# A change to a kernel

A Trainium2 kernel in raw Bass. Each change is traced through the code before it is run; then its result is given, and at the end why.

## The inputs

The reference program's inputs, by name, type and shape:

~~~text
x: float32 [32, 128, 128]
ctx_1024: float32 [32, 77, 128]
mask_BxSxS2_ik0: int32 [32, 128, 77]
mask_1x1xSxS2_ik0: int32 [1, 1, 128, 77]
L0_xattn_Wq: float32 [128, 1024]
L0_xattn_Wk: float32 [128, 1024]
L0_xattn_Wv: float32 [128, 1024]
L0_xattn_Wo: float32 [1024, 128]
L0_ffn_kernel: float32 [128, 128]
L0_ffn_bias: float32 [128]
L0_ffn_a: float32 [128, 16]
L0_ffn_b: float32 [16, 128]
L1_xattn_Wq_w: float32 [128, 128]
L1_xattn_Wq_b: float32 [128]
L1_xattn_Wk_w: float32 [128, 128]
L1_xattn_Wk_b: float32 [128]
L1_xattn_Wv_w: float32 [128, 128]
L1_xattn_Wv_b: float32 [128]
L1_xattn_Wo_w: float32 [128, 128]
L1_xattn_Wo_b: float32 [128]
L1_ffn_w_gate: float32 [512, 128]
L1_ffn_w_up: float32 [512, 128]
L1_ffn_w_down: float32 [128, 512]
~~~

## The kernel

This version passes the check below. Parts that the changes do not touch are left out, as marked.

~~~python
import math
from contextlib import ExitStack
import numpy as np
import concourse.bass as bass
from concourse import mybir
ALU = mybir.AluOpType
ACT = mybir.ActivationFunctionType
F32 = mybir.dt.float32
BF16 = mybir.dt.bfloat16
F32R = mybir.dt.float32r
I32 = mybir.dt.int32
AX = mybir.AxisListType.X
R_ADD = bass.bass_isa.ReduceOp.add
R_MAX = bass.bass_isa.ReduceOp.max
B, S, D, KL = 32, 128, 128, 77
PAIRS = B // 2
# ... lines 17 to 19 left out
FF = 512
# ... lines 21 to 28 left out
def constants():
# ... lines 30 to 48 left out
    rows = np.arange(128)
    blk = (rows[:, None] // DK1 % 8 == np.arange(8)[None, :]).astype(np.float32)
    half = (rows[:, None] // 64 == np.arange(2)[None, :]).astype(np.float32)
    eighth = ((rows[:, None] // RPAD == np.arange(8)[None, :]) & (rows[:, None] % RPAD < KR)).astype(np.float32)
    return {
        "c_rope": rope, "c_id": np.eye(128, dtype=np.float32), "c_idb": bits(np.eye(128)),
        "c_fold0": bits(fold0), "c_fold1": bits(fold1),
        "c_blocks": np.concatenate([blk, half, eighth], 1),
# ... lines 57 to 64 left out
class Steps:
    def __init__(self, engine, sem):
        self.engine, self.sem, self.n, self.base = engine, sem, 0, 0
# ... lines 68 to 70 left out
    def wait(self):
        self.engine.wait_ge(self.sem, self.base + self.n)
# ... lines 73 to 75 left out
    def enter(self, i, first, per):
        self.before, self.per = self.n, per
        self.base, self.n = i * per + (self.before - first * per), 0
    def leave(self, turns):
        assert self.n == self.per, (self.n, self.per)
        self.base, self.n = 0, self.before + self.per * turns
# ... lines 82 to 103 left out
class FfnWeights:
# ... lines 105 to 132 left out
    def turn(self, pe, bank):
        tensor, ident = self.nc.tensor, self.t["ident"]
        pe.wait_ge(self.row_max, 1)
        tensor.transpose(bank[:, 0:D], self.w_max[:].broadcast_to([D, D]), ident[:])
        tensor.transpose(bank[0:16, D:2 * D], self.t["f0"]["lora_a"][:], ident[:]).then_inc(self.turned, 1)
# ... lines 138 to 141 left out
class Layer1Start:
# ... lines 143 to 180 left out
    def rows(self, dve, steps, p):
        dve.wait_ge(self.rstd_ready, p + 1)
        dve.wait_ge(self.turned, p)
        for j in range(2):
            last = self.nc.vector.tensor_scalar(self.xhat[:, j, :], self.t["x"][:, 2 * p + j, :], self.mv[:, j, 0:1],
                                                self.rstd[:, j:j + 1], ALU.subtract, ALU.mult)
            if j == 0:
                steps.did(last)
        last.then_inc(self.xhat_ready, 1)
    def bias(self, pool, p, bias, ready):
        pool.wait_ge(*ready)
        pool.wait_ge(self.xhat_ready, p + 1)
        rows = self.t["x"][:, bass.ds(2 * p, 2), :]
        self.nc.gpsimd.tensor_tensor(rows, rows, bias[:].broadcast_to([S, 2, D]), ALU.add).then_inc(self.bias_added, 1)
class LastFfnFront:
    G = 4
    def __init__(self, nc, ctx, t):
        sb = lambda name, shape, dt: ctx.enter_context(nc.sbuf_tensor("f1_" + name, shape, dt))
        sem = lambda name: ctx.enter_context(nc.semaphore("f1_" + name))
        G, NC = self.G, FF // 128
# ... lines 201 to 206 left out
        self.st6, self.mv = sb("st6", [S, G, 6], F32), sb("mv", [S, G, 2], F32)
        self.var, self.rstd = sb("var", [S, G], F32), sb("rstd", [S, G, 1], F32)
        self.xhat = sb("xhat", [S, G, D], F32)
        self.x_max, self.step, self.x_scale = sb("x_max", [S, G], F32), sb("step", [S, G], F32), sb("x_scale", [S, G, 1], F32)
        self.x_step, self.g_step, self.u_step = (sb(n, [S, B], F32) for n in ("x_step", "g_step", "u_step"))
        self.xt = sb("xt", [S, G, D], F32)
        self.magic_set, self.w_sums, self.w_means, self.means_read, self.w_quant, self.w_turned, self.w_ready = (
            sem(n) for n in ("magic_set", "w_sums", "w_means", "means_read", "w_quant", "w_turned", "w_ready"))
        self.stats_ready, self.rstd_ready, self.scale_ready, self.xt_ready, self.x_turned, self.xqT_ready, self.steps_ready = (
            sem(n) for n in ("stats_ready", "rstd_ready", "scale_ready", "xt_ready", "x_turned", "xqT_ready", "steps_ready"))
# ... lines 217 to 247 left out
    def turn_weight(self, pe, n, bank):
        pe.wait_ge(self.w_quant, n + 1)
        pe.wait_ge(self.w_ready, n)
        for c in range(FF // 128):
            last = self.nc.tensor.transpose(bank[:].bitcast(BF16)[:, 128 * c:128 * c + 128], self.w_q[n][:, c, :],
                                            self.t["identb"][:])
        last.then_inc(self.w_turned, 1)
    def copy_weight(self, act, n, bank):
        act.wait_ge(self.w_turned, n + 1)
        self.nc.scalar.copy(self.wT[n][:], bank[:].bitcast(BF16)[:, 0:FF].rearrange("p (c d) -> p c d", d=128)).then_inc(
            self.w_ready, 1)
    def gather(self, steps, g, some):
        for j in some:
            steps.did(self.nc.vector.bn_stats(self.st6[:, j, :], self.t["x"][:, self.G * g + j, :]))
    def aggregate(self, steps):
        vector = self.nc.vector
        steps.wait()
        steps.did(vector.memset(self.var[:], EPS))
        for j in range(self.G):
            steps.did(vector.bn_aggr(self.mv[:, j, :], self.st6[:, j, :]))
    def variances(self, steps):
        vector = self.nc.vector
        steps.wait()
        vector.tensor_scalar(self.var[:], self.mv[:, :, 1], EPS, None, ALU.add).then_inc(self.stats_ready, 1)
    def inverse_deviation(self, pool, g):
        pool.wait_ge(self.stats_ready, g + 1)
        self.nc.gpsimd.tensor_tensor(self.rstd[:, :, 0], self.var[:], self.t["minus_half"][:, 0:self.G], ALU.pow).then_inc(
# ... lines 275 to 280 stand in the diff
    def row_maxima(self, steps):
        steps.wait()
        steps.did(self.nc.vector.tensor_reduce(self.x_max[:], self.xhat[:], AX, ALU.max, apply_absolute_value=True))
    def row_steps(self, steps, g):
        vector = self.nc.vector
        steps.wait()
        steps.link(vector.tensor_scalar(self.step[:], self.x_max[:], 1e-5, 1.0 / 127.0, ALU.max, ALU.mult))
        vector.reciprocal(self.x_scale[:, :, 0], self.step[:]).then_inc(self.scale_ready, 1)
        steps.did(vector.tensor_copy(self.x_step[:, bass.ds(self.G * g, self.G)], self.step[:]))
    def weighted_steps(self, steps, lo, hi):
        vector, part = self.nc.vector, slice(lo, hi)
        steps.wait()
        vector.tensor_scalar(self.g_step[:, part], self.x_step[:, part], self.w_mean[:, 0:1], None, ALU.mult)
        vector.tensor_scalar(self.u_step[:, part], self.x_step[:, part], self.w_mean[:, 1:2], None,
                             ALU.mult).then_inc(self.steps_ready, 1)
    def round_rows(self, act, g):
        act.wait_ge(self.scale_ready, g + 1)
        for j in range(self.G):
            last = self.nc.scalar.activation(self.xt[:, j, :], self.xhat[:, j, :], ACT.Identity, bias=self.plus_magic[:, 0, :],
                                             scale=self.x_scale[:, j, :])
        last.then_inc(self.xt_ready, 1)
    def rows(self, pe, g, bank):
        pe.wait_ge(self.xt_ready, g + 1)
        for j in range(self.G):
            last = self.nc.tensor.transpose(bank[:, S * j:S * j + S], self.xt[:, j, :], self.t["ident"][:])
        last.then_inc(self.x_turned, 1)
    def rows_in(self, act, g, bank):
        act.wait_ge(self.x_turned, g + 1)
        self.nc.scalar.activation(self.xqT[:, bass.ds(self.G * g, self.G), :], bank[:].rearrange("p (j s) -> p j s", s=S),
                                  ACT.Identity, bias=self.minus_magic[:, 0:1]).then_inc(self.xqT_ready, 1)
def layer0_attention(nc, ctx, t):
# ... lines 312 to 352 left out
    pa, ps, po = bank[0:2], bank[2:5], bank[5:8]
# ... lines 354 to 366 left out
    X_CHUNKS = 8
# ... lines 368 to 384 left out
    def pairs_loop(engine, slot, steps=None, per=0):
        for p in (0, 1):
            slot(2 * p, p, p % 2, 0, True)
            slot(2 * p + 1, p, p % 2, 1, True)
        with engine.Fori(1, PAIRS // 2 - 1) as i:
            if steps:
                steps.enter(i, 1, per)
            for half in range(2):
                p = 2 * i + half
                for j in range(2):
                    slot(4 * i + 2 * half + j, p, half, j, True)
        if steps:
            steps.leave(PAIRS // 2 - 2)
        for p in (PAIRS - 2, PAIRS - 1):
            for j in range(2):
                slot(2 * p + j, p, p % 2, j, p < PAIRS - 1)
    def more_pre(p):
        return not isinstance(p, int) or p + 2 < PAIRS
    def pair(p, n):
        return isinstance(p, int) and p == n
    def last_pair(p):
        return pair(p, PAIRS - 1)
    def a_count(p, task):
        return 6 * p + task[1] + 1 - task[0]
    def x_chunk(i):
        rows = slice(B // X_CHUNKS * i, B // X_CHUNKS * (i + 1))
        return x[:, rows, :], t["x_dram"][rows].rearrange("b s d -> s b d")
    def sync(sp, second):
# ... lines 413 to 425 left out
        def slot(b, p, P, j, more):
            if j == 0 and more:
                load_next(p, P)
        def load_next(p, P):
            if isinstance(p, int) and p + 2 >= PAIRS:
# ... lines 431 to 433 left out
        pairs_loop(sp, slot)
    def gpsimd(pool, second):
        steps = Steps(pool, pool_step)
# ... lines 437 to 466 left out
        def slot(b, p, P, j, more):
            if j == 0:
                if more:
                    for k in range(Q_GROUPS):
                        rope_turn(p + 1, 1 - P, k)
                if more_pre(p):
                    pre(p + 2)
            elif more:
                for k in range(2):
                    rope_keys(p + 1, 1 - P, k)
                if pair(p, PAIRS - 2):
                    t["start"].deviation(pool, 0)
        pairs_loop(pool, slot, steps, 12)
    def vector(dve, second):
        steps = Steps(dve, dve_step)
        def masks(p, P):
            dve.wait_ge(inputs_in[P], 32 * (p // 2) + 32 if isinstance(p, int) else (p - P) * 16 + 32)
# ... lines 484 to 507 left out
        def split_turned(p, P):
            dve.wait_ge(hi_ready, p + 1)
            nc.vector.tensor_tensor(xT_lo[:], pa[0][:, 0:2 * S], xT_hi[:].bitcast(F32), ALU.subtract).then_inc(a_free[0], 1)
            nc.vector.tensor_tensor(ctxT_lo[P][:], ctxT[:], ctxT_hi[P][:].bitcast(F32), ALU.subtract).then_inc(ctx_ready, 1)
        def rope_queries(p, P, k):
# ... lines 513 to 516 left out
            pv = pa[bk][:]
# ... lines 518 to 522 left out
        def rope_keys(p, P, k):
# ... lines 524 to 527 left out
            pv = pa[bk][:, 0:n * KL]
# ... lines 529 to 533 left out
        def rope_last_keys(p, P):
# ... lines 535 to 538 left out
            pv = pa[bk][:, 0:n * KL]
            view = lambda a: a[:, 0:n * KL].rearrange("p (n s) -> p n s", s=KL)
            steps.link(nc.vector.tensor_tensor(view(k_turned[0]), view(pa[bk]),
                                               rope[:, 3:4, 0:KL].broadcast_to([128, n, KL]), ALU.mult))
            steps.did(nc.vector.tensor_tensor(view(pa[bk]), view(pa[bk]),
# ... lines 544 to 548 left out
        def maxima(b, P, j):
            for m in range(3):
# ... lines 551 to 553 left out
                if m < 2:
                    rows = am[P][:, j, first:first + 2 * n - 1:2]
                else:
                    rows = am[P][:, j, first:first + 4].rearrange("p (i e) -> p e i", e=2)
                nc.vector.tensor_reduce(rows, ps[bk][:, 0:n * KL].rearrange("p (h k) -> p h k", k=KL),
# ... lines 559 to 598 left out
        def slot(b, p, P, j, more):
            first = isinstance(b, int) and b == 0
            if j == 0:
                if last_pair(p):
                    t["start"].rows(dve, steps, 0)
                    t["ffn_weights"].quantise(dve, steps, pa[0])
# ... lines 605 to 609 left out
                if last_pair(p):
                    t["ffn_weights"].add_lora(dve, steps, pa[0])
# ... lines 612 to 620 left out
                if more_pre(p):
                    statistics(p + 2)
                    masks(p + 2, P)
            else:
# ... lines 625 to 627 left out
                if more_pre(p):
# ... lines 629 to 637 left out
                if pair(p, PAIRS - 2):
# ... lines 639 to 641 left out
                if pair(p, PAIRS - 2):
                    t["ffn_weights"].row_maxima(dve)
                    t["start"].masks(dve, steps)
                if more_pre(p):
                    split_turned(p + 2, P)
        pairs_loop(dve, slot, steps, 46)
        next(second)
        residual(B - 1)
    def scalar(act, second):
        def transposed(p, P):
            act.wait_ge(a_full[0], a_count(p, TURN) + 1)
            nc.scalar.copy(ctxT[:], pa[0][:, 2 * S:2 * S + 2 * KL])
            nc.scalar.copy(ctxT_hi[P][:], pa[0][:, 2 * S:2 * S + 2 * KL])
            nc.scalar.copy(xT_hi[:], pa[0][:, 0:2 * S]).then_inc(hi_ready, 1)
        def values_in(p, P, v):
            bk = V_TASK[v][0]
            act.wait_ge(a_full[bk], a_count(p, V_TASK[v]) + 1)
            nc.scalar.copy(vs[P][:, v // 2, 8 * (v % 2):8 * (v % 2) + 8, 0:DK0],
                           pa[bk][0:KL, :].rearrange("p (h d) -> p h d", d=DK0)).then_inc(a_free[bk], 1)
# ... lines 661 to 701 left out
        def slot(b, p, P, j, more):
            first = isinstance(b, int) and b == 0
            if j == 0:
                exps(b, (0,))
                if not first:
                    turned_out(b - 1, 0)
                values_in(p, P, 3)
                exps(b, (1, 2, 3))
                if not first:
                    turned_out(b - 1, 1)
                if more:
                    cast_queries(p + 1, 1 - P, 0)
                    values_in(p + 1, 1 - P, 0)
                if last_pair(p):
                    next(second)
                fold_in(b + 1)
                if more:
                    cast_queries(p + 1, 1 - P, 1)
                    cast_queries(p + 1, 1 - P, 2)
            else:
                exps(b, (0, 1))
                turned_out(b - 1, 0)
                turned_out(b - 1, 1)
                exps(b, (2, 3))
                if more:
                    cast_queries(p + 1, 1 - P, 3)
                    for k in range(3):
                        cast_keys(p + 1, 1 - P, k)
                    values_in(p + 1, 1 - P, 1)
                    values_in(p + 1, 1 - P, 2)
                if more_pre(p):
                    transposed(p + 2, P)
                if more:
                    fold_in(b + 1)
                if last_pair(p):
                    next(second)
        pairs_loop(act, slot)
        turned_out(B - 1, 0)
        turned_out(B - 1, 1)
    def tensor(pe, second):
        def transposes(p, P):
            pe.wait_ge(xhat_ready, p + 1)
            pe.wait_ge(a_free[0], a_count(p, TURN))
            for j in range(2):
                nc.tensor.transpose(pa[0][:, j * S:(j + 1) * S], xhat[:, j, :], t["ident"][:])
            for j in range(2):
                last = nc.tensor.transpose(pa[0][:, 2 * S + j * KL:2 * S + (j + 1) * KL], ctx_in[P][:, j, :],
# ... lines 749 to 754 left out
        def project_queries(p, ks):
            for k in ks:
# ... lines 757 to 760 left out
                for i in range(2):
                    cols = slice(256 * k + 128 * i, 256 * k + 128 * i + 128)
                    last = split_product(pa[bk][:, 256 * i:256 * i + 256], wq_hi[:, cols], wq_lo[:, cols], xT_hi[:], xT_lo[:])
                last.then_inc(a_full[bk], 1)
        def project_keys(p, k):
# ... lines 766 to 768 left out
            for i in range(hi - lo):
                last = nc.tensor.matmul(pa[bk][:, 2 * KL * i:2 * KL * i + 2 * KL],
                                        wk[:, 128 * (lo + i):128 * (lo + i) + 128], ctxT[:], start=True, stop=True)
            last.then_inc(a_full[bk], 1)
        def project_values(p, P, v):
# ... lines 774 to 776 left out
            rows, cols = slice(KL * (v // 2), KL * (v // 2) + KL), slice(512 * (v % 2), 512 * (v % 2) + 512)
            split_product(pa[bk][0:KL, :], ctxT_hi[P][:, rows], ctxT_lo[P][:, rows], wv_hi[:, cols],
# ... lines 779 to 802 left out
        def scores(b, P, j, half):
            pair = (2 * half, 2 * half + 1)
            for g in pair:
                pe.wait_ge(s_free[ST_BANK[g]], ST_COUNT[g](b))
            for i in range(4):
                for g in pair:
# ... lines 809 to 812 left out
            for g in pair:
# ... lines 814 to 817 left out
        def values(b, P, j, r):
            for g in PV_GROUPS[r]:
                pe.wait_ge(s_free[ST_BANK[g]], ST_COUNT[g](b) + 1)
            if r == 2 and not (isinstance(b, int) and b == 0):
                pe.wait_ge(out_added, b)
            for i, h in enumerate(PV_HEADS[r]):
                for rows in HALVES:
                    last = nc.tensor.matmul(po[r][rows, VW * i:VW * (i + 1)], probs[:, PROBS_SLOT[h], rows], vs[P][:, j, h, :],
# ... lines 826 to 862 left out
        def slot(b, p, P, j, more):
            first = isinstance(b, int) and b == 0
            if j == 0:
# ... lines 866 to 868 left out
                if last_pair(p):
                    pe.wait_ge(a_free[0], 6 * PAIRS)
                    t["ffn_weights"].turn(pe, pa[0])
# ... lines 872 to 879 left out
                if last_pair(p):
                    t["ffn_weights"].lora(pe, pa[0])
# ... lines 882 to 890 left out
            else:
# ... lines 892 to 914 left out
                if more_pre(p):
# ... lines 916 to 920 left out
        pairs_loop(pe, slot)
        next(second)
        out_projection(B - 1)
    return dict(sync=sync, gpsimd=gpsimd, vector=vector, scalar=scalar, tensor=tensor)
def layer1_attention(nc, ctx, t):
# ... lines 926 to 960 left out
    m_full, fold_ready, maxima_ready, half_done = sem("m_full"), sem("fold_ready"), sem("maxima_ready"), sem("half_done")
    vals_ready = sem("vals_ready")
    keys_ready, cast_done = [sem(f"keys_ready{j}") for j in range(2)], [sem(f"cast_done{j}") for j in range(2)]
    o_full, o_free = [sem(f"o_full{i}") for i in range(2)], [sem(f"o_free{i}") for i in range(2)]
    dve_step, pool_step = sem("dve_step"), sem("pool_step")
    t["second_free"] = o_free
    f_xT_ready, f_product, f_done = (sem(n) for n in ("f_xT_ready", "f_product", "f_done"))
    pa, pm, px, pr, ps, po = bank[0], bank[1], bank[2:4], bank[4], bank[5:7], bank[7]
    first_free, first_added = t["first_free"], t["first_added"]
    SCORES = (ps[0][:], ps[1][:], pr[:, 256:512])
    TURNED, PROJECTED = po[:, 256:256 + S], po[:, 384:384 + D]
    MAXIMA = px[0][:].bitcast(BF16)[0:FOLD, 0:S]
    HALVES = (slice(0, S // 2), slice(S // 2, S))
# ... lines 974 to 993 stand in the diff
        return isinstance(p, int) and p == n
    def spread(engine, P, j):
        engine.tensor_tensor(
            keys[P][:, j, 0:512].rearrange("p (h k) -> p h k", k=KM),
            k1[:, j:j + 1, 0:KM].broadcast_to([D, 8, KM]),
            BLK.rearrange("p (h a) -> p h a", a=1).broadcast_to([D, 8, KM]), ALU.mult)
        return engine.tensor_tensor(
            keys[P][:, j, 512:640].rearrange("p (h k) -> p h k", k=RPAD)[:, :, 0:KR],
# ... lines 1002 to 1014 stand in the diff
        sp.wait_ge(masks_ready, 1)
        load(0, 0)
        load(1, 1)
        pairs_loop(sp, slot)
        yield
    def gpsimd(pool, third):
        steps = Steps(pool, pool_step)
        pool.wait_ge(masks_ready, 1)
        pool.wait_ge(t["first_scores"][0], 4 * (B - 2))
        for i in range(2):
            nc.gpsimd.memset(keys[i][:, :, 512:].rearrange("p j (h k) -> p j h k", k=RPAD)[:, :, :, KR:], 0.0).then_inc(setup, 1)
        nc.gpsimd.memset(ctx8[:], 0.0).then_inc(setup, 1)
        pool.wait_ge(setup, 3)
# ... lines 1028 to 1036 left out
        def out_bias(p):
            pool.wait_ge(setup, 3)
            pool.wait_ge(xhat_ready, p + 1)
            rows = x[:, bass.ds(2 * p, 2), :]
            nc.gpsimd.tensor_tensor(rows, rows, bo[:].broadcast_to([S, 2, D]), ALU.add).then_inc(bias_added, 1)
# ... lines 1042 to 1052 left out
                last = nc.gpsimd.tensor_tensor(
                    vals[P][:, j, 1, :, 0:DK1].rearrange("p (r h) d -> p r h d", r=2),
                    vtmp[:, j, 1, :].rearrange("p (r h d) -> p r h d", r=2, d=DK1),
                    EIGHTH.rearrange("p (a h b) -> p a h b", a=1, b=1).broadcast_to([128, 2, 8, DK1]), ALU.mult)
                last.then_inc(vals_ready, 1)
        def ffn_bias(p):
            start.bias(pool, p, bias0, (setup, 3))
        front.magic(pool)
        ffn_bias(0)
        start.deviation(pool, 1)
        deviation(0)
        out_bias(0)
        ffn_bias(1)
        spread_keys(0, 0)
# ... lines 1067 to 1082 stand in the diff
                out_bias(p + 2)
        pairs_loop(pool, slot, steps, 4)
        yield
    def vector(dve, third):
        steps = Steps(dve, dve_step)
        def statistics(p):
            dve.wait_ge(fold_set, 1)
            dve.wait_ge(f_done, p + 1)
            for j in range(2):
                steps.did(nc.vector.bn_stats(st6[:, j, :], x[:, 2 * p + j, :]))
            steps.wait()
            steps.did(nc.vector.memset(var[:], EPS))
            for j in range(2):
                steps.did(nc.vector.bn_aggr(mv[:, j, :], st6[:, j, :]))
# ... lines 1097 to 1107 left out
        def queries(p, P):
            dve.wait_ge(k_ready, p + 1)
            nc.vector.scalar_tensor_tensor(q1[P][:], pa[:, 0:2 * S].rearrange("p (j s) -> p j s", s=S), bq[:, 0:1],
# ... lines 1111 to 1128 left out
        def ffn_residual(p):
            dve.wait_ge(f_product, p + 1)
            dve.wait_ge(start.bias_added, p + 1)
            rows = x[:, bass.ds(2 * p, 2), :]
            nc.vector.tensor_tensor(rows, pm[:, 0:2 * D].rearrange("p (j d) -> p j d", d=D), rows, ALU.add).then_inc(f_done, 1)
        dve.wait_ge(mask_turned, 1)
        steps.did(nc.vector.tensor_copy(fold[:], pm[:].bitcast(BF16)[0:FOLD, 0:S]))
        steps.did(nc.vector.tensor_copy(kept_all[:], pm[:, 128:128 + 2 * S].rearrange("p (j s) -> p j s", s=S)))
        nc.vector.tensor_tensor(bo[:, 0, :], pm[:, 384:384 + D], bo[:, 0, :], ALU.add).then_inc(fold_set, 1)
        steps.wait()
        yield
        start.statistics(steps, 1)
        ffn_residual(0)
        statistics(0)
        yield
        normalised_rows(0)
        start.rows(dve, steps, 1)
        yield
        ffn_residual(1)
        statistics(1)
        queries(0, 0)
        yield
# ... lines 1151 to 1157 stand in the diff
            if not first:
                normalise(b - 1)
            if j == 0 and more_pre(p):
                start.rows(dve, steps, p + 2)
            if j == 1 and more_pre(p):
                ffn_residual(p + 2)
                statistics(p + 2)
            if turn(P, j, g, 0):
                front.gather(steps, g, (0, 1, 2))
            if turn(P, j, g, 1):
                front.gather(steps, g, (3,))
                front.aggregate(steps)
            if turn(P, j, g, 2):
# ... lines 1171 to 1177 stand in the diff
            if pair(p, 1) and j == 0:
                front.weight_steps(dve, steps, pm)
            if pair(p, PAIRS - 2):
                front.quantise_weight(steps, j)
# ... lines 1182 to 1188 stand in the diff
                front.variances(steps)
            if not first:
                dve.wait_ge(bias_added, p + j)
                residual(b - 1)
            if j == 0 or more:
                maxima(b + 1)
            if j == 0 and more:
                queries(p + 1, 1 - P)
        pairs_loop(dve, slot, steps, 56)
        normalise(B - 1)
        next(third)
        residual(B - 1)
    def scalar(act, third):
        def transposed(p, P):
            act.wait_ge(a_turned, p + 1)
            nc.scalar.copy(xT[:], pa[:, 0:2 * S])
            nc.scalar.copy(ctxT[:], pa[:, 2 * S:2 * S + 2 * KL]).then_inc(turned_in, 1)
# ... lines 1206 to 1210 left out
        def keys_in(p):
            act.wait_ge(qk_full, p + 1)
            act.wait_ge(keys_ready[1], p)
            nc.scalar.activation(k1[:], pa[:, 2 * S:2 * S + 2 * KL].rearrange("p (j k) -> p j k", k=KL), ACT.Identity,
                                 bias=bk[:, 0:1]).then_inc(k_ready, 1)
        def values_in(p):
            act.wait_ge(values_full, p + 1)
            act.wait_ge(vals_ready, 2 * p)
            nc.scalar.copy(vtmp[:].rearrange("p j m d -> p (j m d)"), pa[:]).then_inc(vals_in, 1)
# ... lines 1220 to 1237 left out
        def ffn_turned(p):
            act.wait_ge(start.turned, p + 1)
            act.wait_ge(f_product, p)
            nc.scalar.copy(f_xT[:], pm[:, 0:2 * S].rearrange("p (j s) -> p j s", s=S)).then_inc(f_xT_ready, 1)
        act.wait_ge(setup, 3)
        act.wait_ge(fold_set, 1)
        ffn_turned(0)
        yield
        transposed(0, 0)
        ffn_turned(1)
        keys_in(0)
        repeat_context(0)
        cast_queries(0, 0)
        cast_keys(0, 0, 0)
# ... lines 1252 to 1258 stand in the diff
                transposed(p + 1, 1 - P)
            if j == 1 and more:
                cast_keys(p + 1, 1 - P, 0)
            if not first:
                turned_out(b - 1)
            exps(b)
            if j == 0:
                if more_pre(p):
                    ffn_turned(p + 2)
                if more:
                    keys_in(p + 1)
                    repeat_context(p + 1)
                    cast_queries(p + 1, 1 - P)
# ... lines 1272 to 1281 stand in the diff
                front.copy_weight(act, 1 + j, pa)
        act.wait_ge(front.magic_set, 2)
        pairs_loop(act, slot)
        next(third)
        turned_out(B - 1)
    def tensor(pe, third):
        def transposes(p, P):
            pe.wait_ge(xhat_ready, p + 1)
            pe.wait_ge(inputs_in[P], 16 * (p // 2) + 16 if isinstance(p, int) else (p - P) * 8 + 16)
            pe.wait_ge(vals_in, p)
            for j in range(2):
                nc.tensor.transpose(pa[:, j * S:(j + 1) * S], xhat[:, j, :], t["ident"][:])
            for j in range(2):
                last = nc.tensor.transpose(pa[:, 2 * S + j * KL:2 * S + (j + 1) * KL], ctx_in[P][:, j, :],
                                           t["ident"][0:KL, 0:KL])
            last.then_inc(a_turned, 1)
        def queries_keys(p):
            pe.wait_ge(turned_in, p + 1)
            nc.tensor.matmul(pa[:, 0:2 * S], wq[:], xT[:], start=True, stop=True)
            nc.tensor.matmul(pa[:, 2 * S:2 * S + 2 * KL], wk[:], ctxT[:], start=True, stop=True).then_inc(qk_full, 1)
        def values_rows(p):
            pe.wait_ge(q_ready, p + 1)
            pe.wait_ge(ctx_repeated, p + 1)
            for j in range(2):
                nc.tensor.matmul(pa[:, 2 * j * D:(2 * j + 1) * D], ctx2[:, j, :, :], wv[:], start=True, stop=True)
                last = nc.tensor.matmul(pa[:, (2 * j + 1) * D:(2 * j + 2) * D], ctx8[:, j, :, :], wv[:],
# ... lines 1308 to 1338 left out
        def scores(b, P, j):
            for g in (2, 1, 0):
                pe.wait_ge(s_free[g], b)
            def score(g, i, half, tile, first):
                return nc.tensor.matmul(SCORES[g][:, i * S:(i + 1) * S], keys[P][FEATURES[half], j, 128 * tile:128 * tile + 128],
                                        q1[P][FEATURES[half], j, :], start=first, stop=False, skip_group_check=True)
# ... lines 1345 to 1360 left out
        def values(b, p, P, j):
            pe.wait_ge(vals_ready, 2 * p + 2)
            pe.wait_ge(o_free[1], 2 * b)
            if isinstance(b, int) and b == 0:
                pe.wait_ge(first_added, B)
            N = DK1 + 1
            for tile in range(8):
                if tile % 4 == 0:
                    pe.wait_ge(s_free[tile // 4], b + 1)
                for rows in HALVES:
                    nc.tensor.matmul(po[rows, 2 * N * tile:2 * N * (tile + 1)], probs[:, tile, rows],
# ... lines 1372 to 1374 left out
            for r in range(2):
                for rows in HALVES:
                    last = nc.tensor.matmul(po[rows, 8 * N * r:8 * N * (r + 1)], probs[:, 8 + r, rows],
# ... lines 1378 to 1387 left out
        def ffn_turn(p):
            pe.wait_ge(start.xhat_ready, p + 1)
            pe.wait_ge(f_done, p)
            for j in range(2):
                last = nc.tensor.transpose(pm[:, j * S:(j + 1) * S], start.xhat[:, j, :], t["ident"][:])
            last.then_inc(start.turned, 1)
        def ffn_project(p):
            pe.wait_ge(f_xT_ready, p + 1)
            for j in range(2):
                last = nc.tensor.matmul(pm[:, j * D:(j + 1) * D], f_xT[:, j, :], w0[:], start=True, stop=True)
            last.then_inc(f_product, 1)
        pe.wait_ge(masks_ready, 1)
        pe.wait_ge(first_free[1], 6 * PAIRS)
        nc.tensor.transpose(pm[:].bitcast(BF16)[0:FOLD, 0:S], am[:], t["identb"][:])
        for j in range(2):
            nc.tensor.transpose(pm[:, 128 + j * S:128 + (j + 1) * S], kept_row[:], t["ident"][:])
        nc.tensor.matmul(pm[:, 384:384 + D], bv[:].broadcast_to([D, S]), wo[:], start=True, stop=True).then_inc(mask_turned, 1)
# ... lines 1405 to 1408 left out
        pe.wait_ge(ffn_ready, 1)
        ffn_project(0)
        yield
        pe.wait_ge(first_free[0], 6 * PAIRS)
        transposes(0, 0)
        ffn_turn(1)
        yield
        queries_keys(0)
        ffn_project(1)
        yield
        values_rows(0)
        yield
        pe.wait_ge(setup, 11)
# ... lines 1422 to 1428 stand in the diff
            scores(b, P, j)
            if not first:
                turn_out(b - 1)
            folds(b)
            if j == 0:
                score_maxima(b + 1, p, P, 1, first)
            elif more:
                score_maxima(b + 1, p + 1, 1 - P, 0, False)
            else:
                out_projection(b - 1)
            if pair(p, 1) and j == 0:
                pe.wait_ge(front.means_read, 1)
            if j == 0 and more_pre(p):
                ffn_turn(p + 2)
            if j == 0 and more:
                queries_keys(p + 1)
            if j == 1 and more:
                values_rows(p + 1)
            if pair(p, PAIRS - 2) and j == 1:
                front.turn_weight(pe, 0, pm)
            if pair(p, PAIRS - 1):
                front.turn_weight(pe, 1 + j, pa)
            values(b, p, P, j)
# ... lines 1452 to 1460 stand in the diff
                turn_maxima(b + 1)
        pairs_loop(pe, slot)
        next(third)
        turn_out(B - 1)
        out_projection(B - 1)
    return dict(sync=sync, gpsimd=gpsimd, vector=vector, scalar=scalar, tensor=tensor)
def layer1_ffn(nc, ctx, t):
    sb = lambda name, shape, dt: ctx.enter_context(nc.sbuf_tensor("f1_" + name, shape, dt))
    sem = lambda name: ctx.enter_context(nc.semaphore("f1_" + name))
    x, bank = t["x"], t["bank"]
    G = 4
    TURNS, UNITS = B // G, B // 2
    NC = FF // 128
    front = t["front"]
    wT, g_step, u_step, xqT = front.wT, front.g_step, front.u_step, front.xqT
    down_step, plus_magic, minus_magic = front.down_step, front.plus_magic, front.minus_magic
    LAST = TURNS - 1
# ... lines 1478 to 1488 left out
    pX, pU, pG, pH, pY = bank[0], (bank[1], bank[4]), bank[2:4], bank[5:7], bank[7]
    def sync(sp):
        def store(g):
            sp.wait_ge(y_free, G * g + G)
            sp.dma_start(t["out"][bass.ds(G * g, G)].rearrange("b s d -> s b d"),
                         x[:, bass.ds(G * g, G), :]).then_inc(t["x_out"], 16)
        with sp.Fori(0, TURNS) as g:
# ... lines 1496 to 1498 left out
    def gpsimd(pool):
        front.inverse_deviation(pool, LAST)
        yield
    def vector(dve):
        steps = Steps(dve, dve_step)
# ... lines 1504 to 1517 left out
            nc.vector.reciprocal(h_scale[h][:], h_step[:]).then_inc(hid_scaled, 1)
        def residual(u):
            h = u % 2
            dve.wait_ge(y_full, 2 * u + 2)
            for e in range(2):
                nc.vector.scalar_tensor_tensor(x[:, 2 * u + e, :], pY[:, D * e:D * e + D], d_step[h][:, e:e + 1],
                                               x[:, 2 * u + e, :], ALU.mult, ALU.add).then_inc(y_free, 1)
        dve.wait_ge(front.steps_ready, 1)
        for e in range(2):
            hidden(0, e)
        yield
        for u in range(UNITS):
            hidden_steps(u)
# ... lines 1531 to 1536 stand in the diff
                hidden(u + 1, 0)
            if u == 0:
                front.aggregate(steps)
            if u + 1 < UNITS:
                hidden(u + 1, 1)
            if u == 0:
                front.variances(steps)
            if u == 1:
                front.normalised_rows(dve, steps, LAST)
            if u == 2:
                front.row_maxima(steps)
# ... lines 1548 to 1554 stand in the diff
            for e in range(2):
                if u > 0:
                    act.wait_ge(h_free, 2 * (u - 1) + e + 1)
                act.wait_ge(gate_full, 2 * u + e + 1)
                nc.scalar.activation(silu[:, e, :], pG[e][:], ACT.Silu,
                                     scale=g_step[:, 2 * u + e:2 * u + e + 1]).then_inc(silu_ready, 1)
        def round_hidden(u):
            h = u % 2
            act.wait_ge(hid_scaled, u + 1)
            for e in range(2):
                nc.scalar.activation(ht[:, e, :], hid[h][:, e, :], ACT.Identity, bias=plus_magic[:, 0, :],
                                     scale=h_scale[h][:, e:e + 1]).then_inc(ht_ready, 1)
        def hidden_in(u):
            for e in range(2):
                act.wait_ge(h_turned, 2 * u + e + 1)
                nc.scalar.activation(hqT[:, e], pH[e][:].rearrange("p (c s) -> p c s", s=S), ACT.Identity,
                                     bias=minus_magic[:, 0:1]).then_inc(hqT_ready, 1)
        act.wait_ge(front.steps_ready, 1)
# ... lines 1573 to 1595 stand in the diff
                             start=True, stop=True).then_inc(gate_full, 1)
            nc.tensor.matmul(pU[e][:], xqT[:, 2 * u + e, :], wT[1][:].rearrange("p c d -> p (c d)"),
                             start=True, stop=True).then_inc(up_full, 1)
        def turn_hidden(u):
            for e in range(2):
                pe.wait_ge(ht_ready, 2 * u + e + 1)
                if u > 0:
                    pe.wait_ge(hqT_ready, 2 * (u - 1) + e + 1)
                for c in range(NC):
                    last = nc.tensor.transpose(pH[e][:, S * c:S * c + S], ht[:, e, S * c:S * c + S], t["ident"][:])
                last.then_inc(h_turned, 1)
        def down(u):
            for e in range(2):
                pe.wait_ge(hqT_ready, 2 * u + e + 1)
                if u == 0:
                    pe.wait_ge(t["second_free"][1], 2 * B)
                elif e == 0:
                    pe.wait_ge(y_free, 2 * u)
                for c in range(NC):
                    last = nc.tensor.matmul(pY[:, D * e:D * e + D], hqT[:, e, c, :],
                                            wT[2][:, c, :], start=c == 0, stop=c == NC - 1)
                last.then_inc(y_full, 1)
        for e in range(2):
            gate_up(0, e)
        yield
        for u in range(UNITS):
            if u + 1 < UNITS:
                gate_up(u + 1, 0)
            if u > 0:
# ... lines 1625 to 1632 stand in the diff
def build(nc, t):
    with ExitStack() as top:
        sb = lambda name, shape, dt: top.enter_context(nc.sbuf_tensor(name, shape, dt))
        t["x"] = sb("x_all", [S, B, D], F32)
        t["ident"] = sb("ident", [128, 128], F32)
        t["identb"] = sb("identb", [128, 128], BF16)
        t["minus_half"] = sb("minus_half", [S, 4], F32)
        single = [top.enter_context(nc.psum_tensor(f"bank{i}", [128, 512], F32)) for i in range(5)]
        t["bank56"] = top.enter_context(nc.psum_tensor("bank56", [128, 1024], F32))
        single.append(top.enter_context(nc.psum_tensor("bank7", [128, 512], F32)))
        t["bank"] = [*single[0:5], t["bank56"][:, 0:512], t["bank56"][:, 512:1024], single[5]]
        t["ids_in"] = top.enter_context(nc.semaphore("ids_in"))
        t["x_out"] = top.enter_context(nc.semaphore("x_out"))
# ... lines 1646 to 1650 left out
        def program(engine, name):
            last = third[name](engine)
            after = second[name](engine, last)
            first[name](engine, after)
# ... lines 1655 to 1681 left out
def kernel(**inputs):
# ... lines 1683 to 1692 left out
    t["out"] = nc.dram_tensor("out", (B, S, D), F32, kind="ExternalOutput").ap()
    build(nc, t)
    return run_bass_kernel_spmd(nc, [arrays], core_ids=[0]).results[0]["out"]
~~~

## The check

Each version is built for the chip and then run in the instruction-level simulator with its race detector on. The run must end, and the outputs must be finite and agree with the reference within bounds. A version can fail by a data race, a semaphore race, a deadlock, NaN or inf, wrong values, a read of memory that it has not written, or a refusal by the build. The simulator fills memory that was never written with NaN and refuses most reads of bytes that still belong to an earlier tile. The race detector takes semaphore waits and drains, with what follows from them, as order. Queue order serves between TensorE's matmuls and transposes, except in the row-tile case below; on another engine it does not order a compute instruction's write after an earlier compute instruction's read, whatever the distance. It also counts as data races, when nothing orders them, two engines on one PSUM bank and 32-partition quadrant, reads included; two matmuls from different row tiles of one tiling mode into one bank and quadrant; and two Pool instructions in which different Q7 cores both read or both write the same 16 partitions, the cores being counted from each operand's start partition. A wait on an engine's compute instruction covers its earlier compute instructions. Most reads of SBUF or PSUM bytes last written under another tensor's name are refused, padding included.

## Change 1, to the kernel above

~~~diff
--- before.py
+++ after.py
@@ -275,6 +275,8 @@
             self.rstd_ready, 1)
     def normalised_rows(self, dve, steps, g):
         dve.wait_ge(self.rstd_ready, g + 1)
+        if not isinstance(g, int) or g > 0:
+            dve.wait_ge(self.xt_ready, g)
         for j in range(self.G):
             steps.did(self.nc.vector.tensor_scalar(self.xhat[:, j, :], self.t["x"][:, self.G * g + j, :], self.mv[:, j, 0:1],
                                                    self.rstd[:, j, :], ALU.subtract, ALU.mult))
@@ -974,20 +976,20 @@
     BLK, HALF, EIGHTH = (blocks[:, 0:8], blocks[:, 8:10], blocks[:, 10:18])
     FEATURES = (slice(0, D // 2), slice(D // 2, D))
     def pairs_loop(engine, slot, steps=None, per=0):
-        for p in (0, 1):
-            for j in range(2):
-                slot(2 * p + j, p, p % 2, j, True, None)
-        with engine.Fori(1, PAIRS // 2 - 1) as i:
+        for p in range(4):
+            for j in range(2):
+                slot(2 * p + j, p, p % 2, j, True, p // 2 - 1, p // 2 - 2)
+        with engine.Fori(2, PAIRS // 2 - 1) as i:
             if steps:
-                steps.enter(i, 1, per)
+                steps.enter(i, 2, per)
             for half in range(2):
                 for j in range(2):
-                    slot(4 * i + 2 * half + j, 2 * i + half, half, j, True, i - 1)
+                    slot(4 * i + 2 * half + j, 2 * i + half, half, j, True, i - 1, i - 2)
         if steps:
-            steps.leave(PAIRS // 2 - 2)
+            steps.leave(PAIRS // 2 - 3)
         for p in (PAIRS - 2, PAIRS - 1):
             for j in range(2):
-                slot(2 * p + j, p, p % 2, j, p < PAIRS - 1, PAIRS // 2 - 2)
+                slot(2 * p + j, p, p % 2, j, p < PAIRS - 1, p // 2 - 1, p // 2 - 2)
     def more_pre(p):
         return not (isinstance(p, int) and p + 2 >= PAIRS)
     def pair(p, n):
@@ -1002,13 +1004,13 @@
             k1[:, j:j + 1, KM:KL].broadcast_to([D, 8, KR]),
             BLK.rearrange("p (h a) -> p h a", a=1).broadcast_to([D, 8, KR]), ALU.mult)
     def turn(P, j, g, at):
-        return g is not None and 2 * P + j == at
+        return 2 * P + j == at and not (isinstance(g, int) and g < 0)
     front = t["front"]
     front.xqT = t["spent"]["qb"][:].rearrange("p (b s) -> p b s", s=S)
     def sync(sp, third):
         def load(p, P):
             sp.dma_start(ctx_in[P][:], t["ctx"][bass.ds(2 * p, 2)].rearrange("b k d -> k b d")).then_inc(inputs_in[P], 16)
-        def slot(b, p, P, j, more, g):
+        def slot(b, p, P, j, more, g, prev):
             if j == 0 and more and not (isinstance(p, int) and p + 2 >= PAIRS):
                 sp.wait_ge(turned_in, p + 1)
                 load(p + 2, P)
@@ -1067,16 +1069,17 @@
         deviation(1)
         spread_values(0, 0)
         out_bias(1)
-        def slot(b, p, P, j, more, g):
+        def slot(b, p, P, j, more, g, prev):
             if j == 0 and more_pre(p):
                 start.deviation(pool, p + 2)
+            if turn(P, j, g, 2):
+                front.inverse_deviation(pool, g)
+            if j == 0 and more_pre(p):
                 ffn_bias(p + 2)
             if j == 0 and more:
                 spread_keys(p + 1, 1 - P)
             if j == 1 and more_pre(p):
                 deviation(p + 2)
-            if turn(P, j, g, 1):
-                front.inverse_deviation(pool, g)
             if j == 1 and more:
                 spread_values(p + 1, 1 - P)
             if j == 1 and more_pre(p):
@@ -1151,7 +1154,7 @@
         maxima(0)
         yield
         normalised_rows(1)
-        def slot(b, p, P, j, more, g):
+        def slot(b, p, P, j, more, g, prev):
             first = isinstance(b, int) and b == 0
             if j == 0 and more_pre(p):
                 start.statistics(steps, p + 2)
@@ -1171,7 +1174,8 @@
                 front.normalised_rows(dve, steps, g)
             if turn(P, j, g, 3):
                 front.row_maxima(steps)
-                front.row_steps(steps, g)
+            if turn(P, j, prev, 0):
+                front.row_steps(steps, prev)
             if pair(p, 0):
                 for n in (0, 1) if j == 0 else (2,):
                     front.weight_sum(dve, steps, n)
@@ -1182,7 +1186,7 @@
             if pair(p, PAIRS - 1) and j == 0:
                 front.quantise_weight(steps, 2)
             if pair(p, PAIRS - 1) and j == 1:
-                front.weighted_steps(steps, 0, B - front.G)
+                front.weighted_steps(steps, 0, B - 2 * front.G)
             if j == 1 and more_pre(p):
                 normalised_rows(p + 2)
             if turn(P, j, g, 1):
@@ -1252,7 +1256,7 @@
         yield
         values_in(0)
         cast_keys(0, 0, 1)
-        def slot(b, p, P, j, more, g):
+        def slot(b, p, P, j, more, g, prev):
             first = isinstance(b, int) and b == 0
             fold_in(b)
             if j == 0 and more:
@@ -1272,10 +1276,10 @@
             elif more:
                 values_in(p + 1)
                 cast_keys(p + 1, 1 - P, 1)
-            if turn(P, j, g, 3):
-                front.round_rows(act, g)
-            if turn(P, j, g, 3):
-                front.rows_in(act, g, pm)
+            if turn(P, j, prev, 1):
+                front.round_rows(act, prev)
+            if turn(P, j, prev, 1):
+                front.rows_in(act, prev, pm)
             if pair(p, PAIRS - 2) and j == 1:
                 front.copy_weight(act, 0, pm)
             if pair(p, PAIRS - 1):
@@ -1422,7 +1426,7 @@
         score_maxima(0, 0, 0, 0, True)
         yield
         turn_maxima(0)
-        def slot(b, p, P, j, more, g):
+        def slot(b, p, P, j, more, g, prev):
             first = isinstance(b, int) and b == 0
             if j == 0 and more:
                 transposes(p + 1, 1 - P)
@@ -1452,9 +1456,9 @@
             if pair(p, 0) and j == 1:
                 pe.wait_ge(f_done, 3)
                 front.turn_sums(pe, pm)
-            if turn(P, j, g, 3):
+            if turn(P, j, prev, 1):
                 pe.wait_ge(f_done, p + 3 if more_pre(p) else PAIRS)
-                front.rows(pe, g, pm)
+                front.rows(pe, prev, pm)
             if j == 0 and more_pre(p):
                 ffn_project(p + 2)
             if j == 0 or more:
@@ -1531,6 +1535,7 @@
             if u > 0:
                 residual(u - 1)
             if u == 0:
+                front.row_steps(steps, LAST - 1)
                 dve.wait_ge(t["second_free"][1], 2 * B)
                 front.gather(steps, LAST, range(G))
             if u + 1 < UNITS:
@@ -1548,7 +1553,7 @@
             if u == 3:
                 front.row_steps(steps, LAST)
             if u == 4:
-                front.weighted_steps(steps, B - G, B)
+                front.weighted_steps(steps, B - 2 * G, B)
         residual(UNITS - 1)
     def scalar(act):
         def gate(u):
@@ -1573,23 +1578,23 @@
         gate(0)
         yield
         for u in range(UNITS):
-            if u + 1 == UNITS - 2:
+            if u + 1 == UNITS - 4:
                 act.wait_ge(front.steps_ready, 2)
             if u + 1 < UNITS:
                 gate(u + 1)
             round_hidden(u)
-            if u == 5:
-                front.round_rows(act, LAST)
-            if u == 6:
-                front.rows_in(act, LAST, pX)
+            if u in (2, 5):
+                front.round_rows(act, LAST - 1 + u // 5)
+            if u in (3, 6):
+                front.rows_in(act, LAST - 1 + u // 6, pX)
             hidden_in(u)
     def tensor(pe):
         def gate_up(u, e):
             if u == 0:
-                pe.wait_ge(front.xqT_ready, LAST)
+                pe.wait_ge(front.xqT_ready, LAST - 1)
                 pe.wait_ge(front.w_ready, 3)
-            elif u == UNITS - 2:
-                pe.wait_ge(front.xqT_ready, LAST + 1)
+            elif u >= UNITS - 4:
+                pe.wait_ge(front.xqT_ready, u // 2 + 1)
             if u > 0:
                 pe.wait_ge(h_free, 2 * (u - 1) + e + 1)
             nc.tensor.matmul(pG[e][:], xqT[:, 2 * u + e, :], wT[0][:].rearrange("p c d -> p (c d)"),
@@ -1625,8 +1630,8 @@
                 down(u - 1)
             if u + 1 < UNITS:
                 gate_up(u + 1, 1)
-            if u == 6:
-                front.rows(pe, LAST, pX)
+            if u in (3, 6):
+                front.rows(pe, LAST - 1 + u // 6, pX)
             turn_hidden(u)
         down(UNITS - 1)
     return dict(sync=sync, gpsimd=gpsimd, vector=vector, scalar=scalar, tensor=tensor)
~~~

### Trace

**Step 1. The diff, hunk by hunk.**
- `normalised_rows`: new DVE wait, `xt_ready >= g` for g > 0, guarding `xhat`.
- `pairs_loop`: pairs 0 to 3 peeled; `Fori(2, 7)`; `enter(i, 2, per)`; `leave(5)`; new argument `prev`.
- `turn`: negative integers excluded instead of `None`.
- `sync` slot: signature only.
- Pool slot: `inverse_deviation` moves from turn 1 to turn 2 (`rstd`, `rstd_ready`).
- DVE slot: `row_steps(prev)` at turn 0 (`x_max`, `step`, `x_scale`, `x_step`); `weighted_steps(0, 24)`.
- ACT slot: `round_rows(prev)` and `rows_in(prev, pm)` at turn 1 (`xt`, `pm`, `xqT`).
- PE slot: `rows(prev, pm)` at turn 1.
- FFN DVE: `row_steps(LAST - 1)` at u = 0; `weighted_steps(24, 32)` at u = 4.
- FFN ACT: `steps_ready` 2 awaited at u = 11; `round_rows` of 6 and 7 at u = 2 and 5; `rows_in` at u = 3 and 6.
- FFN PE: `xqT_ready` thresholds change; `rows` of 6 and 7 at u = 3 and 6 into `pX`.

**Step 2. Indices.** Pairs 0 and 1 give g = -1, prev = -2. Pairs 2 and 3 give g = 0, prev = -1. The loop runs i = 2..6, with g = 1..5 and prev = 0..4. The tail has g = 6, prev = 5. Attention thus performs maxima for groups 0..6, and steps, rounding and turning for groups 0..5. Group 6 finishes in the FFN and group 7 is wholly there. No group is skipped or doubled.

**Step 3. Do the step counters still match?** Each loop trip holds one gather set, one aggregate, one normalisation, one maximum and one `row_steps`, as before, so `per` = 56 stays. Five trips match `leave(5)`, and `i * per + before - 2 * per` gives `before` at i = 2. Pool keeps its own 4, since `inverse_deviation` signals `rstd_ready`, not a step.

**Step 4. `rstd` after the Pool move.** `variances` signals `stats_ready` g+1 at DVE turn 1. Pool waits for it at turn 2, and DVE waits for `rstd_ready` g+1 before normalising at turn 2. Pool's preceding `start.deviation` depends on the early statistics in the DVE slot. No cycle appears in printed lines.

**Step 5. `x_max` and `xhat` across the split.** `row_maxima(g)` at turn 3 is followed by `row_steps` of that group at the next turn 0, behind `steps.wait()`. ACT reads `xhat` at turn 1. DVE overwrites it at turn 2 after `xt_ready >= g`. At i = 2, g = 1 needs 1 and `round_rows(0)` gives 1. At the tail, g = 6 needs 6 and `round_rows(5)` gives 6. The attention part closes on the new wait.

**Step 6. `pm` in an ordinary trip.** PE at turn 1 has p = 2i and waits for `f_done` p + 3. `ffn_project(p + 2)` was issued at j = 0, and DVE runs `ffn_residual(p + 2)` early at j = 1, so the product is evacuated before `rows` overwrites `pm`. The next `ffn_turn` is in the following slot, where the ordering against ACT's read passes through folds and outputs that are partly left out. No fault can be drawn from those missing lines.

**Step 7. `pm` in the tail, p = 14, j = 1.** Here prev = 5 and P = 0, so `turn(P, j, prev, 1)` holds. Does anything else use `pm` in that slot?
- PE first meets `front.turn_weight(pe, 0, pm)`, which puts the transposed bf16 weight 0 in the first 256 fp32 words.
- PE then issues `values`, waits for `f_done` 16, and issues `front.rows(pe, prev, pm)`, which writes all 512 fp32 columns. Nothing between waits for `w_ready` 1.
- ACT first issues `round_rows(5)`, then `rows_in(5, pm)`, which waits for `x_turned` 6, and only then `front.copy_weight(act, 0, pm)`.

So the weight is overwritten before it is copied, on every schedule: `x_turned` 6 comes from the overwriting transposes. The old code met turn 3 in p = 13, before weight 0 enters `pm`, and in p = 15, where weights 1 and 2 use `pa` and `turn_weight(1, ...)` has waited for `w_ready` 1, so `pm` was not shared this way. All accesses are ordered, so this is no data race.

**Step 8. What does the copy read?** It reads `bank[:].bitcast(BF16)[:, 0:FF]`, now halves of fp32 words from `xt`. These are `xhat * scale + plus_magic`. The constant's value is left out. Rounding signed integers by add and subtract needs 1.5 * 2^23, which is 0x4B400000. A rounded value of -1 is then 0x4B3FFFFF and -127 is 0x4B3FFF81. Their low halves, 0xFFFF to 0xFF81, are bf16 NaNs. Normalised rows contain negative values, so `wT[0]` receives NaNs, and `gate_up` reads that tensor.

**Step 9. The new wait in the FFN.** DVE at u = 1 runs `normalised_rows(dve, steps, LAST)` and now needs `xt_ready` 7. Attention supplied 6. The seventh is `round_rows(6)`, which ACT issues at u = 2 after `round_hidden(2)`. That waits for `hid_scaled` 3, raised by DVE's `hidden_steps(2)`, which is behind the u = 1 wait. DVE has then supplied only two. This is a certain cycle, but it lies after `copy_weight(0)`: `gate_up(0)` needs `w_ready` 3.

**Step 10. Remaining places.** `weighted_steps(0, 24)` covers groups 0..5 and the later one covers 24..31. `gate_up` for u = 12, 13 needs `xqT_ready` 7, and for u = 14, 15 needs 8; `rows_in` at u = 3 and 6 would supply them. ACT's `steps_ready` 2 at u = 11 precedes `gate(12)`. Operands are the same types as before, so no legality question arises.

**Step 11. Weighing.** Two faults are certain by the printed order. The overwritten `pm` comes first, in pair 14, and puts NaN in `wT[0]` given the usual magic constant. The FFN cycle comes later and would be the reported failure if non-finite values were examined only at the end. The check counts NaN on the way, so the forecast is NaN at the weight copy or its first use, with a hang as the close alternative.

Verdict before the run: it produces NaN or inf (chance of passing: 2 in 100).

### Result

The version produced NaN or inf.

~~~text
NonfiniteError: bank1 has 16221 nan elements, 24.75128173828125%
~~~

## Trying a fix

Steps 7 and 8 found it: `bank1` is `pm`, and 16221 is 24.75% of the 65536 bf16 values `copy_weight` reads. Weight 0 must follow group 5's `rows_in`. Step 9's cycle needs `round_rows(6)` at u = 1, keeping the `xhat` wait.

~~~diff
--- before.py
+++ after.py
@@ -1449,6 +1449,4 @@
             if j == 1 and more:
                 values_rows(p + 1)
-            if pair(p, PAIRS - 2) and j == 1:
-                front.turn_weight(pe, 0, pm)
             if pair(p, PAIRS - 1):
                 front.turn_weight(pe, 1 + j, pa)
@@ -1460,4 +1458,7 @@
                 pe.wait_ge(f_done, p + 3 if more_pre(p) else PAIRS)
                 front.rows(pe, prev, pm)
+            if pair(p, PAIRS - 2) and j == 1:
+                pe.wait_ge(front.xqT_ready, prev + 1)
+                front.turn_weight(pe, 0, pm)
             if j == 0 and more_pre(p):
                 ffn_project(p + 2)
@@ -1584,5 +1585,5 @@
                 gate(u + 1)
             round_hidden(u)
-            if u in (2, 5):
+            if u in (1, 5):
                 front.round_rows(act, LAST - 1 + u // 5)
             if u in (3, 6):
~~~

PE now waits for `xqT_ready` 6 before weight 0 enters `pm`; ACT already runs `rows_in(5)` before `copy_weight(0)`, so no cycle arises there. At u = 1, `round_rows(6)` needs `scale_ready` 7 from u = 0 and `hid_scaled` 2, both ahead of the DVE wait. `xt` stays intact until `rows` at u = 3. The remaining risk is an unseen ordering in the FFN, which the failed run never reached. Chance of passing: 86 in 100.

The patched version passed the check.

The run confirms that the patched version meets the check; it was not run on a chip. The patch cures the overwrite and keeps the whole change, giving up only the early turn of weight 0 before `values`. The FFN move was not run alone. "must follow" and "needs" are too strong: copying weight 0 out before the rows, with PE waiting for `w_ready` 1 before `rows`, would also remove the overwrite (not run), and `normalised_rows` at u = 2 would also remove the cycle.

## Why change 1 failed

The deciding rule: a result in a PSUM bank that is still needed must be read before another write replaces it. Before the change `rows` ran at turn 3, so its last two uses of `pm` were in pairs 13 and 15. By the second of them `turn_weight(1, ...)` had already waited for `w_ready` 1. The semaphores fix the wrong order, so a chip would also copy wrong weights (not run).

The trace in hindsight. Step 7 decided it. Step 8 rested on a left-out magic constant; the count of NaN fits its low-half arithmetic. Its "needs" is too strong: 1.25 * 2^23 would round the same values and give the same low halves. Step 6 left the next `ffn_turn` open because of left-out lines; the patched version keeps those lines and meets the check.

Step 9's second fault was not reached by the failing run. By the printed order, the patched version lacks it: `round_rows(6)` at u = 1 stands behind `hid_scaled` 2 and `scale_ready` 7, both of which DVE raises before its wait for `xt_ready` 7.

To carry over. When pipelined work moves to another slot of a loop, list every other user of the same PSUM bank there, in the peeled slots too, and check that each result still needed is read before another write replaces it. Check also that a newly added wait is met by work that does not itself stand behind that wait.
